# A change to a kernel

A Trainium2 kernel in raw Bass. Each change is traced through the code before it is run; then its result is given, and at the end why.

## The inputs

From the reference program:

~~~python
kernel_name = 'mk_seq_postln_d2_jaxref_r8_e1a34d'
~~~

The reference program's inputs, by name, type and shape:

~~~text
L0_attn_x: float32 [2, 512, 256]
L0_attn_Wq: float32 [256, 256]
L0_attn_Wk: float32 [256, 256]
L0_attn_Wv: float32 [256, 256]
L0_attn_Wo: float32 [256, 256]
L0_ffn_SU_ug: float32 [256]
L0_ffn_SU_dp: float32 [1024]
L0_ffn_Wscale_ug: float32 [2048]
L0_ffn_Wscale_dp: float32 [256]
L0_ffn_W_up: float32 [1024, 256]
L0_ffn_W_gate: float32 [1024, 256]
L0_ffn_W_down: float32 [256, 1024]
L1_attn_w_qkv: float32 [3072, 256]
L1_attn_w_out: float32 [256, 2048]
L1_attn_q_norm_w: float32 [64]
L1_attn_k_norm_w: float32 [64]
L1_ffn_w_gate: float32 [1024, 256]
L1_ffn_w_up: float32 [1024, 256]
L1_ffn_w_down: float32 [256, 1024]
~~~

## The kernel

This version passes the check below. Parts that the changes do not touch are left out, as marked.

~~~python
from contextlib import ExitStack
import numpy as np
import concourse.bass as bass
from concourse import mybir
ALU = mybir.AluOpType
ACT = mybir.ActivationFunctionType
AX = mybir.AxisListType
F32 = mybir.dt.float32
F32R = mybir.dt.float32r
BF16 = mybir.dt.bfloat16
P = 128
B, T, C = 2, 512, 256
KB = C // P
TT = T // P
LN_EPS = 1e-5
H0, HD0 = 16, 16
HG = 4
NHG = H0 // HG
ATTN_THRESHOLD, ATTN_EPS = -0.1, 1e-6
W0_AT = [0, 512, 896, 1152]
W0_COLS = 1280
PART_BLOCKS = [[0], [1], [2, 3]]
PART_AT = [(W0_AT[kbs[0]], sum(T - kb * P for kb in kbs)) for kbs in PART_BLOCKS]
INTER = 1024
NI = INTER // P
KV, REP, HD1 = 8, 4, 64
WIN = 64
NQ = T // WIN
GW = (REP + 1) * HD1
GV = GW + HD1
GN = GW + HD1
RMS_EPS = 1e-6
MASKED = -1e30
NIT = B * KV
TENSOR_PASS = [("turn1q", 4, 1), ("out1", 6, 0), ("turn_p", 5, 0), ("turn1q", 4, 0), ("turn1k", 4), ("proj1", 1, 0),
    ("proj1", 1, 1), ("turn_p", 5, 2), ("turn_p", 5, 1), ("scores1", 4, 0), ("pv1", 5, 0), ("scores1", 4, 1),
    ("proj1", 1, 2), ("turn_p", 5, 3), ("proj1", 1, 3), ("out1", 6, 1), ("pv1", 5, 1)]
SCALAR_PASS = [("turn1q", 4, 1), ("squares", 2), ("turn1k", 4), ("turn1q", 4, 0), ("turn_p", 5, 0), ("turn_p", 5, 1),
    ("proj1", 1, 1), ("turn_p", 5, 2), ("proj1", 1, 0), ("exps", 4, 0), ("pv1", 5, 0), ("exps", 4, 1), ("proj1", 1,
    2), ("wout", 5), ("turn_p", 5, 3), ("proj1", 1, 3), ("exps", 4, 2), ("exps", 4, 3), ("pv1", 5, 1)]
VECTOR_PASS = [("turn1q", 4, 1), ("values1", 2), ("turn1k", 4), ("turn1q", 4, 0), ("rope_sums", 3), ("probs", 5, 3),
    ("maxima", 4, 0), ("maxima", 4, 1), ("square_sums", 2), ("normed", 3), ("pv1", 5, 0), ("maxima", 4, 2), ("maxima",
    4, 3), ("probs", 4, 0), ("probs", 4, 1), ("cosines", 2), ("probs", 4, 2), ("pv1", 5, 1)]
GPSIMD_PASS = [("rms_inverses", 3), ("sines", 2), ("wout", 5)]
PASSES = NIT + max(step[1] for step in TENSOR_PASS + SCALAR_PASS + VECTOR_PASS + GPSIMD_PASS)
OUT_BEHIND = max(step[1] for step in TENSOR_PASS if step[0] == "out1")
EARLY_AT = [NI + 5, NI + 6, NI + 7]
EARLY = len(EARLY_AT)
SLOTS = 3
FLAG = 2
RING = 6
FFN1_CHUNKS = [("ug1", c) for c in range(4)] + [("down1", c) for c in range(2)]
WOUT_FIRST = NIT + 1 - next(step[1] for step in SCALAR_PASS if step[0] == "wout")
CHUNKS = ([("x", 0, "split", "dve"), ("w0", 0, "split", "dve"), ("sel", 0, "copy", "dve"),
           ("sel", 1, "copy", "dve"), ("w0", 1, "split", "dve"), ("x", 1, "split", "dve"),
           ("had", 0, "copy", "dve"), ("down0", 0, "tree", "dve"), ("down0", 1, "tree", "dve")]
          + [("ug0", c, "pair", "dve") for c in range(4)]
          + [("msk", 0, "copy", "dve"), ("eye", 0, "copy", "dve")]
          + [("qkv", g, "split", "pool") for g in range(KV)]
          + [("wout", i, "split", "pool") for i in range(WOUT_FIRST)]
          + [ch + ("split", "pool") for i in range(len(FFN1_CHUNKS))
             for ch in [FFN1_CHUNKS[i]] + [("wout", WOUT_FIRST + i)] * (WOUT_FIRST + i < NIT)])
LOADS = [k for k, ch in enumerate(CHUNKS) if ch[2] != "tree"]
CHUNK_NO = {(name, c): k for k, (name, c, _, _) in enumerate(CHUNKS)}
CHUNK_COLS = {"x": 1024, "w0": 1024, "sel": 1024, "had": P, "down0": 1024, "ug0": 1024, "msk": 1024, "eye": P,
              "qkv": KB * GV, "wout": 512, "ug1": 1024, "down1": 1024}
def counted(k, wanted):
    return sum(1 for ch in CHUNKS[:k + 1] if wanted(ch))
def has(i):
    return 0 <= i < NIT
def program_steps():
    s = [("chunk", ("x", 0)), ("chunk", ("w0", 0)), ("chunk", ("sel", 0)), ("chunk", ("sel", 1)), ("qk0", 0),
         ("chunk", ("w0", 1)), ("stack0", 0, 0), ("v0", 0), ("tree",), ("chunk", ("x", 1)), ("chunk", ("had", 0))]
    for n in range(B * NHG + 1):
        now, last, then = divmod(n, NHG), divmod(n - 1, NHG), divmod(n + 1, NHG)
        if n == 1:
            s.append(("chunk", ("down0", 0)))
        if 2 <= n <= 5:
            s.append(("pair", n - 2))
        for part in range(3):
            if n < B * NHG:
                s.append(("scores0",) + now + (part,))
            if n and part < 2:
                s.append(("pv0",) + last + (part,))
            if n == 1 and part == 0:
                s.append(("prep_down", 0))
        if n == 1:
            s.append(("chunk", ("down0", 1)))
        if 2 <= n <= 5:
            s.append(("chunk", ("ug0", n - 2)))
        if n + 1 < B * NHG:
            if n + 1 == NHG:
# ... lines 93 to 144 left out
STEPS = program_steps()
def post_ln_two_layers(nc, dram, out):
    with ExitStack() as ctx:
        def sem(name):
            return ctx.enter_context(nc.semaphore(name))
        def place(scope, name, shape, dt=F32):
            return scope.enter_context(nc.sbuf_tensor(name, [P] + shape, dt))
        def keep(name, shape, dt=F32):
            return place(ctx, name, shape, dt)
# ... lines 154 to 178 left out
        ri0 = keep("row_inverse0", [TT, HG])
        with ExitStack() as s:
            ug0h = place(s, "ug0_high", [4, 1024], F32R)
            ug0l = place(s, "ug0_low", [4, 1024], F32R)
            dn0h = place(s, "down0_high", [2, 1024], F32R)
            dn0l = place(s, "down0_low", [2, 1024], F32R)
            end_a = nc.sbuf_base
        with ExitStack() as s:
            place(s, "below_tree", [4096], F32)
            tree = place(s, "down_tree", [2, NI, C], F32)
        with ExitStack() as s:
            qn = place(s, "roped", [TT, GN], F32)
            wol = place(s, "wout_low", [2, 2, C], F32R)
            qth = place(s, "q_t_high", [2, NQ, 2, WIN], F32R)
            qtl = place(s, "q_t_low", [2, NQ, 2, WIN], F32R)
            kth = place(s, "k_t_high", [2, T], F32R)
            ktl = place(s, "k_t_low", [2, T], F32R)
            pr = place(s, "probs", [4, 4, P], F32)
            end_b = nc.sbuf_base
        hold_a = keep("place_a", [(max(end_a, end_b) - nc.sbuf_base + 3) // 4])
        with ExitStack() as s:
            wt = place(s, "weights_t", [2, HG, W0_COLS], F32)
            sel = place(s, "selectors", [2, 1024], F32R)
            end_a = nc.sbuf_base
        with ExitStack() as s:
            qkvh = place(s, "qkv_high", [KV, KB * GV], F32R)
            qkvl = place(s, "qkv_low", [KV, KB * GV], F32R)
            end_b = nc.sbuf_base
        with ExitStack() as s:
# ... lines 208 to 230 left out
            pl = place(s, "prep_low", [1024], F32R)
        with ExitStack() as s:
            v1 = place(s, "v1_rows", [5, 2, TT, HD1], F32)
            rot1 = place(s, "rope_cos_part", [TT, GW], F32)
            ssq = place(s, "square_sums", [TT * (REP + 1)], F32)
            rr = place(s, "rms_inverse", [2, TT * (REP + 1)], F32)
            negm = place(s, "minus_max", [4, 4], F32)
            psum1 = place(s, "prob_sums", [4, 4], F32)
            pinv = place(s, "prob_inverse", [4, 4], F32)
            place(s, "until_w0_ends", [(w0_end - nc.sbuf_base) // 4])
            ffn0_at = nc.sbuf_base
            prt = place(s, "probs_t", [4, 512], F32)
            ah = place(s, "out1_t_high", [2, T], F32R)
            al = place(s, "out1_t_low", [2, T], F32R)
            woh = place(s, "wout_high", [2, 2, C], F32R)
            ffn1_at = nc.sbuf_base
            qraw = place(s, "qkv_rows", [2, TT, GV], F32)
            rot2 = place(s, "rope_sin_part", [TT, GW], F32)
            sq = place(s, "squares", [TT, GW], F32)
            cos5 = place(s, "cos_weighted", [TT, GW], F32)
            sin5 = place(s, "sin_weighted", [TT, GW], F32)
        with ExitStack() as s:
            place(s, "below_tables", [(ffn1_at - base_c) // 4])
            ctab = place(s, "cos_sin_table", [2, TT, HD1], F32)
            nw = place(s, "norm_weights", [2, GW], F32)
        ffn_buffers = []
        for layer, at in ((0, ffn0_at), (1, ffn1_at)):
# ... lines 258 to 262 left out
        ps = ctx.enter_context(nc.psum_tensor("psum", [P, 8, 512], F32))
# ... lines 264 to 266 left out
        ch_hi = sem("chunk_high")
        ch_lo = {"dve": sem("chunk_low_dve"), "pool": sem("chunk_low_pool")}
        const_in = {name: sem("in_" + name) for name in
                    ("identity", "sign_ug", "sign_dp", "scale_ug", "scale_dp")}
# ... lines 271 to 274 left out
        tables_in = sem("tables_in")
# ... lines 276 to 284 left out
        xn_done = sem("x_rows_ready")
        hi_done = sem("high_of_bank")
        w_mask = sem("weights0_masked")
        tree_done = sem("tree_done")
        dn_hi = sem("down0_high_done")
        dn_lo = sem("down0_low_done")
        hh_done, hl_done = sem("hidden_high_done"), sem("hidden_low_done")
# ... lines 292 to 294 left out
        qn_done = sem("roped_done")
        v1_done = sem("v1_done")
        mx_done = [sem(f"minus_max_done{c}") for c in range(TT)]
        pr_done = [sem(f"probs_done{c}") for c in range(TT)]
        job = {}
        fills = [0] * 8
        ring_at = [0]
        def chunk_wait(eng, key):
            k = CHUNK_NO[key]
            kind, low = CHUNKS[k][2:]
            if kind != "copy":
                eng.wait_ge(ch_hi, counted(k, lambda c: c[2] != "copy"))
            eng.wait_ge(ch_lo[low], counted(k, lambda c: c[3] == low))
        def emptied(eng, *keys):
            for key in keys:
                bank, n = job[key]
                eng.wait_ge(emptied_[bank], n + 1)
        after_out = {}
        unmarked = []
        hi_no = {}
        block = ctx.enter_context(nc.Block())
        @block.tensor
        def _(pe):
            def claim(key, bank=None):
                if bank is None:
                    bank = ring_at[0] % RING
                    ring_at[0] += 1
                job[key] = (bank, fills[bank])
                if fills[bank]:
                    pe.wait_ge(emptied_[bank], fills[bank])
                fills[bank] += 1
                for out in unmarked:
                    after_out[out] = key
                unmarked.clear()
                return ps[:, bank, :], full[bank]
            def three(o, a, b_, first, last, **kw):
                (ah_, al_), (bh_, bl_) = a, b_
                nc.tensor.matmul(o, ah_, bh_, start=first, stop=False, **kw)
                nc.tensor.matmul(o, ah_, bl_, start=False, stop=False, **kw)
                return nc.tensor.matmul(o, al_, bh_, start=False, stop=last, **kw)
            acc = {}
            def x_ready(layer, b):
                if layer == 0:
                    chunk_wait(pe, ("x", b))
                else:
                    emptied(pe, *[("xt", layer, b, kb) for kb in range(KB)])
            def qk0(b):
                x_ready(0, b)
                chunk_wait(pe, ("w0", 0))
                for z in range(2):
                    for m in range(KB):
                        o, done = claim(("qk0", b, z, m))
                        for kb in range(KB):
                            at = z * C + m * P
                            mm = three(o, (w0h[:, 0, kb, at:at + P], w0l[:, 0, kb, at:at + P]),
                                       (xh[:, b, kb, :], xl[:, b, kb, :]), kb == 0, kb == KB - 1)
                        mm.then_inc(done, 1)
            def v0(b):
                chunk_wait(pe, ("w0", 1))
                for half_ in range(2):
                    o, done = claim(("v0", b, half_))
                    for t2 in range(2):
                        t = 2 * half_ + t2
                        for kb in range(KB):
                            mm = three(o[:, t2 * C:(t2 + 1) * C],
                                       (xh[:, b, kb, t * P:(t + 1) * P], xl[:, b, kb, t * P:(t + 1) * P]),
                                       (w0h[:, 1, kb, 0:C], w0l[:, 1, kb, 0:C]), kb == 0, kb == KB - 1)
                    mm.then_inc(done, 1)
            def stack0(b, hg):
                chunk_wait(pe, ("sel", 1))
                for z in range(2):
                    emptied(pe, ("qk0", b, z, hg // 2))
                    for j2 in range(2):
                        j = (2 * hg + j2) % 4
                        o, done = claim(("stack0", b, hg, z, j2))
                        sv = sel[:].rearrange("p z (j l m) -> p z j l m", j=4, l=2)
                        nc.tensor.matmul(o, sv[:, z, j, 0, :], qkh[:, z, hg // 2, :], start=True, stop=False)
                        nc.tensor.matmul(o, sv[:, z, j, 1, :], qkl[:, z, hg // 2, :], start=False,
                                         stop=True).then_inc(done, 1)
            def scores0(b, hg, part):
                if part == 0:
# ... lines 376 to 402 left out
            def turn0(b, hg):
                emptied(pe, ("pv0", b, hg))
                pe.wait_ge(const_in["identity"], 16)
                o, done = claim(("turn0", b, hg), 7)
                for t in range(TT):
                    mm = nc.tensor.transpose(o[:, t * P:(t + 1) * P], osb[:, t * P:(t + 1) * P], ident[:])
                mm.then_inc(done, 1)
            def at0(b):
                emptied(pe, *[("turn0", b, hg) for hg in range(NHG)])
                for kb in range(KB):
                    o, done = claim(("at0", b, kb))
                    for t in range(TT):
                        mm = nc.tensor.transpose(o[:, t * P:(t + 1) * P], an[:, t, kb * P:(kb + 1) * P], ident[:])
                    mm.then_inc(done, 1)
            def wo0(b):
                emptied(pe, *[("at0", b, kb) for kb in range(KB)])
                for half_ in range(2):
                    o, done = claim(("y", 0, b, half_))
                    for t2 in range(2):
                        t = 2 * half_ + t2
                        for kb in range(KB):
                            mm = three(o[:, t2 * C:(t2 + 1) * C],
                                       (ath[:, kb, t * P:(t + 1) * P], atl[:, kb, t * P:(t + 1) * P]),
                                       (w0h[:, 1, kb, C:2 * C], w0l[:, 1, kb, C:2 * C]), kb == 0, kb == KB - 1)
                    mm.then_inc(done, 1)
            def xt(layer, b):
                pe.wait_ge(xn_done, (layer - 1) * B + b + 1)
                for kb in range(KB):
                    o, done = claim(("xt", layer, b, kb))
                    for t in range(TT):
                        mm = nc.tensor.transpose(o[:, t * P:(t + 1) * P], xn[:, b * TT + t, kb * P:(kb + 1) * P],
                                                 ident[:])
                    mm.then_inc(done, 1)
            def prep_ug(c):
                chunk_wait(pe, ("ug0", c))
                for m in range(KB):
                    o, done = claim(("prep_ug", c, m))
                    nc.tensor.matmul(o, had[:], ph[:, m * 512:(m + 1) * 512], start=True, stop=False)
                    nc.tensor.matmul(o, had[:], pl[:, m * 512:(m + 1) * 512], start=False, stop=True).then_inc(done, 1)
            def prep_down(c):
                chunk_wait(pe, ("had", 0))
                chunk_wait(pe, ("down0", c))
                for m in range(2):
                    o, done = claim(("prep_down", c, m))
                    nc.tensor.matmul(o, had[:], ph[:, m * 512:(m + 1) * 512], start=True, stop=False)
                    nc.tensor.matmul(o, had[:], pl[:, m * 512:(m + 1) * 512], start=False,
                                     stop=True).then_inc(done, 1)
            def ffn(layer, n):
                sg, hf, hh, hl = ffn_buffers[layer]
# ... lines 452 to 487 left out
            def proj1(k, t):
# ... lines 489 to 498 left out
                mm.then_inc(done, 1)
            def turn1k(k):
                pe.wait_ge(qn_done, k + 1)
                o, done = claim(("turn1k", k))
                for t in range(TT):
                    mm = nc.tensor.transpose(o[:, t * P:(t + 1) * P], qn[:, t, REP * HD1:GN], ident[:])
                mm.then_inc(done, 1)
            def turn1q(k, hp):
                pe.wait_ge(qn_done, k + 1)
                o, done = claim(("turn1q", k, hp))
                for t in range(TT):
                    mm = nc.tensor.transpose(o[:, t * P:(t + 1) * P], qn[:, t, hp * P:(hp + 1) * P], ident[:])
                mm.then_inc(done, 1)
            def scores1(k, half_):
# ... lines 513 to 520 left out
                for q4 in range(4):
# ... lines 522 to 524 left out
                    for z, (qt, kt) in enumerate(((qth, kth), (qth, ktl), (qtl, kth))):
                        for h2 in range(2):
                            o, done = banks[h2]
                            mm = nc.tensor.matmul(o[:, at:at + k1 - k0], qt[rows[h2], n, qb, :, :].rearrange("p a w -> p (a w)"),
                                                  kt[rows[h2], n, k0:k1], start=False, stop=z == 2,
                                                  skip_group_check=True)
                            if q4 == 3 and z == 2:
                                mm.then_inc(done, 1)
            def turn_p(k, c):
                pe.wait_ge(pr_done[c], k + 1)
                o, done = claim(("turn1p", k, c))
                for q in range(4):
                    mm = nc.tensor.transpose(o[:, q * P:(q + 1) * P], pr[:, c, q, :], ident[:])
                mm.then_inc(done, 1)
            def pv1(k, half_):
                if half_ == 0:
                    pe.wait_ge(v1_done, k + 1)
                o, done = claim(("pv1", k, half_))
                emptied(pe, ("turn1p", k, 2 * half_), ("turn1p", k, 2 * half_ + 1))
                for q4 in range(4):
                    for h2 in range(2):
                        cols = slice(q4 * P, (q4 + 1) * P)
                        mm = nc.tensor.matmul(o[64 * h2:64 * h2 + 64, cols],
                                              v1[:, k % 5, 1 - q4 % 2, 2 * half_ + q4 // 2, :],
                                              prt[:, 2 * half_ + h2, cols], start=True, stop=True)
                mm.then_inc(done, 1)
            acc1 = {}
            def out1(k, half_):
                b, g = divmod(k, KV)
                if g == 0:
                    acc1[half_] = claim(("y", 2, b, half_), 6 + half_)
                if half_ == 0:
                    chunk_wait(pe, ("wout", k))
                emptied(pe, ("pv1", k, half_))
                o, done = acc1[half_]
                for t2 in range(2):
                    t = 2 * half_ + t2
                    for hp in range(2):
                        mm = three(o[:, t2 * C:(t2 + 1) * C],
                                   (ah[:, hp, t * P:(t + 1) * P], al[:, hp, t * P:(t + 1) * P]),
                                   (woh[:, k % 2, hp, :], wol[:, k % 2, hp, :]),
                                   g == 0 and hp == 0 and t2 == 0, g == KV - 1 and hp == 1,
                                   skip_group_check=True)
                if g == KV - 1:
                    mm.then_inc(done, 1)
                unmarked.append((k, half_))
            in_pass = dict(proj1=proj1, turn1k=turn1k, turn1q=turn1q, scores1=scores1, turn_p=turn_p, pv1=pv1, out1=out1)
            def attn1(k):
                for step, behind, *part in TENSOR_PASS:
                    if has(k - behind):
                        in_pass[step](k - behind, *part)
            do = dict(qk0=qk0, v0=v0, stack0=stack0, scores0=scores0, pv0=pv0, turn0=turn0, at0=at0, wo0=wo0, xt=xt,
                      prep_ug=prep_ug, prep_down=prep_down, ffn=ffn, attn1=attn1)
            for step, *args in STEPS:
                if step in do:
                    do[step](*args)
        def take(eng, key):
            bank, n = job[key]
            eng.wait_ge(full[bank], n + 1)
            return ps[:, bank, :], emptied_[bank]
        def filled(eng, key):
            bank, n = job[key]
            eng.wait_ge(full[bank], n + 1)
        def rows_free(eng, k):
            if k >= 2:
                for read in (ss_done, cos_done, sin_done, v1_done):
                    eng.wait_ge(read, k - 1)
        def raw_chunk(eng, k):
            n = LOADS.index(k)
            eng.wait_ge(ch_in[n % SLOTS], 16 * (n // SLOTS + 1))
            return raw[:, n % SLOTS, 0:CHUNK_COLS[CHUNKS[k][0]]]
        def chunk_target(name, c):
            if name == "x":
                return [a[:, c].rearrange("p k t -> p (k t)") for a in (xh, xl)]
            if name == "w0":
                return [a[:, c].rearrange("p k t -> p (k t)") for a in (w0h, w0l)]
            if name in ("ug0", "down0"):
                return [ph[:], pl[:]]
            if name == "wout":
                return [a[:, c % 2].rearrange("p k t -> p (k t)") for a in (woh, wol)]
            return [a[:, c, :] for a in {"qkv": (qkvh, qkvl), "ug1": (ug1h, ug1l), "down1": (dn1h, dn1l)}[name]]
        @block.sync
        def _(sp):
            def load_chunk(n):
                k = LOADS[n]
                name, c = CHUNKS[k][:2]
                if n >= SLOTS:
                    chunk_wait(sp, CHUNKS[LOADS[n - SLOTS]][:2])
                sp.dma_start(raw[:, n % SLOTS, 0:CHUNK_COLS[name]],
                             dram[name][:, c % KV if name == "wout" else c, :]).then_inc(ch_in[n % SLOTS], 16)
            def load_const(tile, name):
                sp.dma_start(tile[:], dram[name]).then_inc(const_in[name], 16)
            for n in range(SLOTS):
                load_chunk(n)
            sp.dma_start(tree[:, 0].rearrange("p a b -> p (a b)"),
                         dram["down0"].rearrange("p c n -> p (c n)")).then_inc(tree_in, 16)
            load_chunk(SLOTS)
            for tile, name in ((ident, "identity"), (scale_dp, "scale_dp"), (sign_dp, "sign_dp"),
                               (scale_ug, "scale_ug"), (sign_ug, "sign_ug")):
                load_const(tile, name)
            load_chunk(SLOTS + 1)
            sp.dma_start(xn[:, 0:TT, :], dram["x_rows"][:, 0:TT, :]).then_inc(rows_in[0], 16)
            for n in range(SLOTS + 2, len(LOADS)):
                if CHUNKS[LOADS[n]][0] == "msk":
                    chunk_wait(sp, ("ug0", 3))
                    sp.dma_start(xn[:, TT:, :], dram["x_rows"][:, TT:, :]).then_inc(rows_in[1], 16)
                    filled(sp, ("y", 0, B - 1, 1))
                    sp.dma_start(ctab[:], dram["cos_sin"]).then_inc(tables_in, 16)
                    sp.dma_start(nw[:], dram["norm_w"]).then_inc(tables_in, 16)
                load_chunk(n)
            for b in range(B):
                sp.wait_ge(xn_done, 3 * B + b + 1)
                sp.dma_start(out[:, b * TT:(b + 1) * TT, :], xn[:, b * TT:(b + 1) * TT, :]).then_inc(stored, 16)
            sp.wait_ge(stored, 16 * B)
        @block.scalar
        def _(act):
            def high(key, dst, **scale):
                o, _ = take(act, key)
                hi_no[key] = len(hi_no) + 1
                if scale:
                    nc.scalar.activation(dst, o, ACT.Copy, **scale).then_inc(hi_done, 1)
                else:
                    nc.scalar.copy(dst, o).then_inc(hi_done, 1)
            def chunk(key):
                k = CHUNK_NO[key]
                name, c, kind, low = CHUNKS[k]
                if kind == "copy":
                    return
                if kind == "split":
                    src = raw_chunk(act, k)
                elif kind == "pair":
                    act.wait_ge(pair_done, c + 1)
                    src = pair[:]
                else:
                    act.wait_ge(tree_done, 1)
                    src = tree[:, 1, 4 * c:4 * c + 4, :].rearrange("p a b -> p (a b)")
                nc.scalar.copy(chunk_target(name, c)[0], src).then_inc(ch_hi, 1)
            def qk0(b):
                for z in range(2):
                    for m in range(KB):
                        high(("qk0", b, z, m), qkh[:, z, m, :])
            def v0(b):
                act.wait_ge(vaug_zero, 1)
                for half_ in range(2):
                    o, done = take(act, ("v0", b, half_))
                    nc.scalar.copy(vaug[:, 2 * half_:2 * half_ + 2, :, 0:HD0],
                                   o.rearrange("p (t h d) -> p t h d", t=2, h=H0)).then_inc(done, 1)
            def stack0(b, hg):
                for j2 in range(2):
                    o, done = take(act, ("stack0", b, hg, 0, j2))
                    nc.scalar.copy(stk[:, hg % 2, 0, j2, :], o).then_inc(done, 1)
            def scores0(b, hg, part):
                act.wait_ge(bias_set, 1)
                at, w = PART_AT[part]
                for h4 in (0, 2):
                    o, done = take(act, ("scores0", b, hg, part, h4))
                    nc.scalar.activation(wt[:, hg % 2, h4, at:at + w], o[:, 0:w], ACT.Relu,
                                         bias=bias0[:]).then_inc(done, 1)
            def pv0(b, hg, half_):
                if half_ == 0:
                    return
                o, done = take(act, ("pv0", b, hg))
                n = b * NHG + hg
                if n:
                    filled(act, ("turn0",) + divmod(n - 1, NHG))
                nc.scalar.copy(osb[:], o).then_inc(done, 1)
            def at0(b):
                for kb in range(KB):
                    high(("at0", b, kb), ath[:, kb, :])
            def xt(layer, b):
                for kb in range(KB):
                    high(("xt", layer, b, kb), xh[:, b, kb, :])
            def prep_ug(c):
                act.wait_ge(const_in["sign_ug"], 16)
                for m in range(KB):
                    high(("prep_ug", c, m), ug0h[:, c, m * 512:(m + 1) * 512], scale=sign_ug[:, m:m + 1])
            def prep_down(c):
                for m in range(2):
                    emptied(act, ("prep_down", c, m))
                    nc.scalar.copy(dn0h[:, c, m * 512:(m + 1) * 512], dtmp[:, m, :]).then_inc(dn_hi, 1)
            def ffn(layer, n):
                sg, hf, hh, hl = ffn_buffers[layer]
# ... lines 707 to 712 left out
                if layer == 0:
                    act.wait_ge(scales_set, 1)
                kw = dict(scale=scale_ug[:, NI + i:NI + i + 1]) if layer == 0 else {}
                nc.scalar.activation(sg[:, n % 2, :], o, ACT.Silu, **kw).then_inc(done, 1)
                emptied(act, ("ffn", layer, n, 0))
                nc.scalar.copy(hh[:, n % 3, :], hf[:, n % 2, :]).then_inc(hh_done, 1)
            def proj1(k, t):
                rows_free(act, k)
                o, done = take(act, ("proj1", k, t))
                nc.scalar.copy(qraw[:, k % 2, t, :], o[:, 0:GV]).then_inc(done, 1)
            def squares(k):
                for t in range(TT):
                    emptied(act, ("proj1", k, t))
                if k:
                    act.wait_ge(ss_done, k)
                nc.scalar.activation(sq[:], qraw[:, k % 2, :, 0:GW], ACT.Square).then_inc(sq_done, 1)
            def turn1k(k):
                high(("turn1k", k), kth[:, k % 2, :])
            def turn1q(k, hp):
                o, _ = take(act, ("turn1q", k, hp))
                hi_no["turn1q", k, hp] = len(hi_no) + 1
                nc.scalar.copy(qth[:, k % 2, :, hp, :], o.rearrange("p (qb w) -> p qb w", qb=NQ)).then_inc(hi_done, 1)
            def exps(k, c):
                o, done = take(act, ("scores1", k, c))
                act.wait_ge(mx_done[c], k + 1)
                if k:
                    filled(act, ("turn1p", k - 1, c))
                for q in range(4):
                    e = nc.scalar.activation(pr[:, c, q, :], o[:, q * P:(q + 1) * P], ACT.Exp,
                                             bias=negm[:, c, q:q + 1], accum_out=psum1[:, c, q:q + 1])
                e.then_inc(done, 1)
            def turn_p(k, c):
                o, done = take(act, ("turn1p", k, c))
                if k:
                    filled(act, ("pv1", k - 1, c // 2))
                nc.scalar.copy(prt[:, c, :], o).then_inc(done, 1)
            def pv1(k, half_):
                o, _ = take(act, ("pv1", k, half_))
                hi_no[("pv1", k, half_)] = len(hi_no) + 1
                nc.scalar.copy(ah[:, :, half_ * 256:(half_ + 1) * 256].rearrange("p hp (q w) -> p q hp w", q=4),
                               o.rearrange("p (q hp w) -> p q hp w", q=4, hp=2)).then_inc(hi_done, 1)
            def wout(k):
                if k >= 2:
                    for half_ in range(2):
                        filled(act, after_out[k - 2, half_])
                chunk(("wout", k))
            in_pass = dict(proj1=proj1, turn1k=turn1k, turn1q=turn1q, turn_p=turn_p, pv1=pv1, squares=squares,
                            exps=exps, wout=wout)
            def attn1(k):
                for step, behind, *part in SCALAR_PASS:
                    if has(k - behind):
                        in_pass[step](k - behind, *part)
            do = dict(chunk=chunk, qk0=qk0, v0=v0, stack0=stack0, scores0=scores0, pv0=pv0, at0=at0, xt=xt,
                      prep_ug=prep_ug, prep_down=prep_down, ffn=ffn, attn1=attn1)
            for step, *args in STEPS:
# ... lines 768 to 770 left out
        def _(dve):
            links = [0]
            def link(ins):
                links[0] += 1
                ins.then_inc(vlink, 1)
                dve.wait_ge(vlink, links[0])
            def low(key, dst, hi, o=None):
                o_, done = take(dve, key)
                dve.wait_ge(hi_done, hi_no[key])
                nc.vector.tensor_tensor(dst, o_ if o is None else o(o_), hi.bitcast(F32), ALU.subtract).then_inc(
                    done, 1)
            def chunk(key):
                k = CHUNK_NO[key]
                name, c, kind, lo = CHUNKS[k]
                if lo != "dve":
                    return
                if kind == "tree":
                    dve.wait_ge(tree_done, 1)
                    r = tree[:, 1, 4 * c:4 * c + 4, :].rearrange("p a b -> p (a b)")
                elif kind == "pair":
                    dve.wait_ge(pair_done, c + 1)
                    r = pair[:]
                else:
                    r = raw_chunk(dve, k)
                if kind != "copy":
                    dve.wait_ge(ch_hi, counted(k, lambda x: x[2] != "copy"))
                    hi, dst = chunk_target(name, c)
                    last = nc.vector.tensor_tensor(dst, r, hi.bitcast(F32), ALU.subtract)
                elif name == "sel":
                    last = nc.vector.tensor_copy(sel[:, c, :], r)
                elif name == "had":
                    last = nc.vector.tensor_copy(had[:], r)
                elif name == "eye":
                    last = nc.vector.tensor_copy(eye2[:], r)
                else:
                    last = nc.vector.tensor_copy(wmask[:].rearrange("p a b -> p (a b)"), r)
                last.then_inc(ch_lo["dve"], 1)
            def qk0(b):
                for z in range(2):
                    for m in range(KB):
                        low(("qk0", b, z, m), qkl[:, z, m, :], qkh[:, z, m, :])
            def stack0(b, hg):
                for j2 in range(2):
                    o, done = take(dve, ("stack0", b, hg, 1, j2))
                    nc.vector.tensor_copy(stk[:, hg % 2, 1, j2, :], o).then_inc(done, 1)
            def scores0(b, hg, part):
                at, w = PART_AT[part]
                for h4 in (1, 3):
                    o, done = take(dve, ("scores0", b, hg, part, h4))
                    nc.vector.tensor_scalar(wt[:, hg % 2, h4, at:at + w], o[:, 0:w], -ATTN_THRESHOLD, 0.0,
                                            ALU.add, ALU.max).then_inc(done, 1)
            def turn0(b, hg):
                o, done = take(dve, ("turn0", b, hg))
                ov = o.rearrange("p (t h w) -> p t h w", t=TT, h=HG)
                link(nc.vector.tensor_scalar(rs0[:], ov[:, :, :, HD0], ATTN_EPS, None, ALU.add))
                link(nc.vector.reciprocal(ri0[:], rs0[:]))
                nc.vector.tensor_tensor(
                    an[:, :, 64 * hg:64 * hg + 64].rearrange("p t (h d) -> p t h d", h=HG), ov[:, :, :, 0:HD0],
                    ri0[:].rearrange("p t (h a) -> p t h a", a=1).to_broadcast([P, TT, HG, HD0]),
                    ALU.mult).then_inc(done, 1)
            def at0(b):
                for kb in range(KB):
                    low(("at0", b, kb), atl[:, kb, :], ath[:, kb, :])
            def xt(layer, b):
                for kb in range(KB):
                    low(("xt", layer, b, kb), xl[:, b, kb, :], xh[:, b, kb, :])
# ... lines 837 to 857 left out
            def prep_ug(c):
                dve.wait_ge(const_in["sign_ug"], 16)
                for m in range(KB):
                    key = ("prep_ug", c, m)
                    o, done = take(dve, key)
                    dve.wait_ge(hi_done, hi_no[key])
                    cols = slice(m * 512, (m + 1) * 512)
                    nc.vector.scalar_tensor_tensor(out=ug0l[:, c, cols], in0=o, scalar=sign_ug[:, m:m + 1],
                                                   in1=ug0h[:, c, cols].bitcast(F32), op0=ALU.mult,
                                                   op1=ALU.subtract).then_inc(done, 1)
# ... lines 868 to 905 left out
            def values1(k):
# ... lines 907 to 916 left out
                nc.vector.tensor_copy(v1[64:128, slot, 1, :, :], r[0:64, :, GW:GV]).then_inc(v1_done, 1)
            def cosines(k):
                if k:
                    dve.wait_ge(qn_done, k)
                for t in range(TT):
                    emptied(dve, ("proj1", k, t))
                if k == 0:
                    dve.wait_ge(tabs_done, 1)
                nc.vector.tensor_tensor(rot1[:], qraw[:, k % 2, :, 0:GW], cos5[:], ALU.mult).then_inc(cos_done, 1)
            def square_sums(k):
                dve.wait_ge(sq_done, k + 1)
                if k:
                    dve.wait_ge(rr_done, k)
                nc.vector.tensor_reduce(ssq[:].rearrange("p (t h) -> p t h", t=TT),
                                        sq[:].rearrange("p t (h d) -> p t h d", d=HD1), AX.X, ALU.add).then_inc(
                                            ss_done, 1)
            def rope_sums(k):
                dve.wait_ge(cos_done, k + 1)
                dve.wait_ge(sin_done, k + 1)
                nc.vector.tensor_tensor(rot1[:], rot1[:], rot2[:], ALU.add).then_inc(rope_sum, 1)
            def normed(k):
                dve.wait_ge(rope_sum, k + 1)
                dve.wait_ge(rr_done, k + 1)
                if k == 0:
                    filled(dve, ("y", 1, B - 1, 1))
                if k:
                    filled(dve, ("turn1k", k - 1))
                    for hp in range(2):
                        filled(dve, ("turn1q", k - 1, hp))
                inverse = rr[:, k % 2, :].rearrange("p (t h a) -> p t h a", t=TT, a=1)
                nc.vector.tensor_tensor(
# ... lines 948 to 950 left out
                nc.vector.tensor_tensor(
                    qn[:, :, 0:REP * HD1].rearrange("p t (h d) -> p t h d", d=HD1),
                    rot1[:, :, 0:REP * HD1].rearrange("p t (h d) -> p t h d", d=HD1),
                    inverse[:, :, 0:REP, :].to_broadcast([P, TT, REP, HD1]), ALU.mult).then_inc(qn_done, 1)
            def turn1k(k):
                low(("turn1k", k), ktl[:, k % 2, :], kth[:, k % 2, :])
            def turn1q(k, hp):
                low(("turn1q", k, hp), qtl[:, k % 2, :, hp, :], qth[:, k % 2, :, hp, :],
                    lambda o: o.rearrange("p (qb w) -> p qb w", qb=NQ))
            def probs(k, c):
                emptied(dve, ("scores1", k, c))
                link(nc.vector.reciprocal(pinv[:, c, :], psum1[:, c, :]))
                nc.vector.tensor_tensor(pr[:, c], pr[:, c],
                                        pinv[:, c, :].rearrange("p (q a) -> p q a", a=1).to_broadcast([P, 4, P]),
                                        ALU.mult).then_inc(pr_done[c], 1)
            def maxima(k, c):
                o, done = take(dve, ("scores1", k, c))
                nc.vector.tensor_reduce(negm[:, c, :], o.rearrange("p (q w) -> p q w", q=4), AX.X, ALU.max,
                                        negate=True).then_inc(mx_done[c], 1)
            def pv1(k, half_):
                cols = slice(half_ * 256, (half_ + 1) * 256)
                low(("pv1", k, half_), al[:, :, cols].rearrange("p hp (q w) -> p q hp w", q=4),
                    ah[:, :, cols].rearrange("p hp (q w) -> p q hp w", q=4),
                    lambda o: o.rearrange("p (q hp w) -> p q hp w", q=4, hp=2))
            in_pass = dict(turn1k=turn1k, turn1q=turn1q, pv1=pv1, maxima=maxima, probs=probs, cosines=cosines,
                           square_sums=square_sums, normed=normed, values1=values1, rope_sums=rope_sums)
            def attn1(k):
                for step, behind, *part in VECTOR_PASS:
                    if has(k - behind):
                        in_pass[step](k - behind, *part)
            do = dict(chunk=chunk, qk0=qk0, stack0=stack0, scores0=scores0, turn0=turn0, at0=at0, xt=xt, ln=ln,
                      prep_ug=prep_ug, prep_down=prep_down, ffn=ffn, rope_tables=rope_tables, attn1=attn1)
            nc.vector.memset(bias0[:], -ATTN_THRESHOLD).then_inc(bias_set, 1)
            nc.vector.memset(vaug[:], 0.0).then_inc(vaug_zero, 1)
            dve.wait_ge(vaug_zero, 1)
            nc.vector.memset(vaug[:, :, :, HD0:HD0 + 1], 1.0).then_inc(vaug_set, 1)
            def tree_step():
                for name in ("scale_ug", "scale_dp"):
                    dve.wait_ge(const_in[name], 16)
                nc.vector.tensor_scalar(scale_ug[:], scale_ug[:], float(C) ** -0.5, None, ALU.mult)
                nc.vector.tensor_scalar(scale_dp[:], scale_dp[:], float(INTER) ** -0.5, None,
                                        ALU.mult).then_inc(scales_set, 1)
# ... lines 993 to 997 left out
        def _(pool):
            links = [0]
            def link(ins):
                links[0] += 1
                ins.then_inc(plink, 1)
                pool.wait_ge(plink, links[0])
            def tree_step():
                pool.wait_ge(tree_in, 16)
                for n, st in enumerate((4, 2, 1)):
                    a = tree[:, n % 2].rearrange("p (g z s) c -> p g z (s c)", z=2, s=st)
                    o = tree[:, 1 - n % 2].rearrange("p (g z s) c -> p g z (s c)", z=2, s=st)
                    nc.gpsimd.tensor_tensor(o[:, :, 0, :], a[:, :, 0, :], a[:, :, 1, :], ALU.add)
                    last = nc.gpsimd.tensor_tensor(o[:, :, 1, :], a[:, :, 0, :], a[:, :, 1, :], ALU.subtract)
                    if st > 1:
                        link(last)
                last.then_inc(tree_done, 1)
            def pair_step(c):
                if c:
                    chunk_wait(pool, ("ug0", c - 1))
                else:
                    pool.wait_ge(dn_lo, 4)
                r = raw_chunk(pool, CHUNK_NO["ug0", c])
                nc.gpsimd.tensor_tensor(pair[:, 0:512], r[:, 0:512], r[:, 512:1024], ALU.add)
                nc.gpsimd.tensor_tensor(pair[:, 512:1024], r[:, 0:512], r[:, 512:1024], ALU.subtract).then_inc(
                    pair_done, 1)
            def chunk(key):
                k = CHUNK_NO[key]
                name, c, kind, lo = CHUNKS[k]
                if lo != "pool":
                    return
                hi, dst = chunk_target(name, c)
                r = raw_chunk(pool, k)
                pool.wait_ge(ch_hi, counted(k, lambda x: x[2] != "copy"))
                nc.gpsimd.tensor_tensor(dst, r, hi.bitcast(F32), ALU.subtract).then_inc(ch_lo["pool"], 1)
            def scores0(b, hg, part):
                emptied(pool, *[("scores0", b, hg, part, h4) for h4 in range(HG)])
                for kb in PART_BLOCKS[part]:
                    w = wt[:, hg % 2, :, W0_AT[kb]:W0_AT[kb] + P]
                    nc.gpsimd.affine_select(w, w, pattern=[[0, HG], [1, P]], compare_op=ALU.is_ge, fill=0.0, base=0,
                                            channel_multiplier=-1).then_inc(w_mask, 1)
            def prep_down(c):
                for m in range(2):
                    cols = slice(m * 512, (m + 1) * 512)
                    pool.wait_ge(dn_hi, 2 * c + m + 1)
                    nc.gpsimd.tensor_tensor(dn0l[:, c, cols], dtmp[:, m, :], dn0h[:, c, cols].bitcast(F32),
                                            ALU.subtract).then_inc(dn_lo, 1)
            def ln(layer, b):
                pool.wait_ge(ln_var, layer * B + b + 1)
                link(nc.gpsimd.tensor_scalar(var_eps[:], mv[:, :, 1], LN_EPS, None, ALU.add))
                nc.gpsimd.tensor_tensor(rstd[:], var_eps[:], half[:, 0:TT], ALU.pow).then_inc(ln_rstd, 1)
            def sines(k):
                for t in range(TT):
                    emptied(pool, ("proj1", k, t))
                if k:
                    pool.wait_ge(rope_sum, k)
                else:
                    pool.wait_ge(tabs_done, 1)
                rv = qraw[:, k % 2, :, 0:GW].rearrange("p t (h z d) -> p t h z d", h=REP + 1, z=2)
                sv = sin5[:].rearrange("p t (h z d) -> p t h z d", h=REP + 1, z=2)
                ov = rot2[:].rearrange("p t (h z d) -> p t h z d", h=REP + 1, z=2)
                for z in range(2):
                    last = nc.gpsimd.tensor_tensor(ov[:, :, :, z, :], rv[:, :, :, 1 - z, :], sv[:, :, :, z, :], ALU.mult)
                last.then_inc(sin_done, 1)
            def rms_inverses(k):
                pool.wait_ge(ss_done, k + 1)
                if k >= 2:
                    pool.wait_ge(qn_done, k - 1)
                r = rr[:, k % 2, :]
                link(nc.gpsimd.tensor_scalar(r, ssq[:], 1.0 / HD1, RMS_EPS, ALU.mult, ALU.add))
                nc.gpsimd.tensor_tensor(r, r, half[:], ALU.pow).then_inc(rr_done, 1)
            def wout(k):
                chunk(("wout", k))
            in_pass = dict(sines=sines, rms_inverses=rms_inverses, wout=wout)
            def attn1(k):
                for step, behind, *part in GPSIMD_PASS:
                    if has(k - behind):
                        in_pass[step](k - behind, *part)
            do = dict(tree=tree_step, pair=pair_step, chunk=chunk, scores0=scores0, prep_down=prep_down, ln=ln, attn1=attn1)
            nc.gpsimd.memset(half[:], -0.5).then_inc(half_set, 1)
            pool.wait_ge(half_set, 1)
            for step, *args in STEPS:
                if step in do:
                    do[step](*args)
def constants():
    f = np.float32
# ... lines 1083 to 1085 left out
    for j in range(4):
        for par in range(2):
            for copy in range(4):
                for i in range(HD0):
                    row, col = HD0 * (2 * j + par) + i, 64 * par + HD0 * copy + i
                    sel[row, 0, j, copy % 2, col] = 1.0
                    sel[row, 1, j, copy // 2, col] = float(HD0) ** -0.5
    q, j = np.arange(WIN)[:, None], np.arange(P)[None, :]
    near = (j > q) & (j <= q + WIN)
# ... lines 1095 to 1097 left out
    msk[:, 0] = np.tile(np.concatenate([first] + [plain] * 7, axis=1), (2, 1))
    eye = np.zeros((P, 1, P), f)
    eye[:, 0] = np.tile(np.eye(WIN, dtype=f), (2, 2))
# ... lines 1101 to 1113 left out
def kernel(L0_attn_x, L0_attn_Wq, L0_attn_Wk, L0_attn_Wv, L0_attn_Wo, L0_ffn_SU_ug, L0_ffn_SU_dp, L0_ffn_Wscale_ug,
# ... lines 1115 to 1119 left out
    def k_rows(w):
        w = a(w).T
        return w.reshape(w.shape[0] // P, P, w.shape[1]).transpose(1, 0, 2)
    def up_gate(up, gate):
        w = np.stack([k_rows(up), k_rows(gate)], axis=2)
        w = w.reshape(P, KB, 2, 4, 2, P).transpose(0, 3, 1, 4, 2, 5)
        return w.reshape(P, 4, 1024)
# ... lines 1127 to 1156 left out
    for name, v in arrays.items():
        v = np.ascontiguousarray(v)
        feed["in_" + name] = v
        dram[name] = nc.dram_tensor("in_" + name, v.shape, mybir.dt.from_np(v.dtype), kind="ExternalInput").ap()
    out = nc.dram_tensor("out", (B, T, C), F32, kind="ExternalOutput").ap()
# ... lines 1162 to 1165 left out
~~~

## The check

Each version is built for the chip and then run in the instruction-level simulator with its race detector on. The run must end, and the outputs must be finite and agree with the reference within bounds. A version can fail by a data race, a semaphore race, a deadlock, NaN or inf, wrong values, a read of memory that it has not written, or a refusal by the build. The simulator fills memory that was never written with NaN and refuses most reads of bytes that still belong to an earlier tile.

## Change 1, to the kernel above

~~~diff
--- before.py
+++ after.py
@@ -39,9 +39,9 @@
     ("proj1", 1, 1), ("turn_p", 5, 2), ("proj1", 1, 0), ("exps", 4, 0), ("pv1", 5, 0), ("exps", 4, 1), ("proj1", 1,
     2), ("wout", 5), ("turn_p", 5, 3), ("proj1", 1, 3), ("exps", 4, 2), ("exps", 4, 3), ("pv1", 5, 1)]
 VECTOR_PASS = [("turn1q", 4, 1), ("values1", 2), ("turn1k", 4), ("turn1q", 4, 0), ("rope_sums", 3), ("probs", 5, 3),
-    ("maxima", 4, 0), ("maxima", 4, 1), ("square_sums", 2), ("normed", 3), ("pv1", 5, 0), ("maxima", 4, 2), ("maxima",
-    4, 3), ("probs", 4, 0), ("probs", 4, 1), ("cosines", 2), ("probs", 4, 2), ("pv1", 5, 1)]
-GPSIMD_PASS = [("rms_inverses", 3), ("sines", 2), ("wout", 5)]
+    ("maxima", 4, 0), ("maxima", 4, 1), ("square_sums", 2), ("normed", 3), ("maxima", 4, 2), ("maxima",
+    4, 3), ("probs", 4, 0), ("probs", 4, 1), ("cosines", 2), ("probs", 4, 2)]
+GPSIMD_PASS = [("rms_inverses", 3), ("sines", 2)]
 PASSES = NIT + max(step[1] for step in TENSOR_PASS + SCALAR_PASS + VECTOR_PASS + GPSIMD_PASS)
 OUT_BEHIND = max(step[1] for step in TENSOR_PASS if step[0] == "out1")
 EARLY_AT = [NI + 5, NI + 6, NI + 7]
@@ -57,9 +57,9 @@
           + [("ug0", c, "pair", "dve") for c in range(4)]
           + [("msk", 0, "copy", "dve"), ("eye", 0, "copy", "dve")]
           + [("qkv", g, "split", "pool") for g in range(KV)]
-          + [("wout", i, "split", "pool") for i in range(WOUT_FIRST)]
-          + [ch + ("split", "pool") for i in range(len(FFN1_CHUNKS))
-             for ch in [FFN1_CHUNKS[i]] + [("wout", WOUT_FIRST + i)] * (WOUT_FIRST + i < NIT)])
+          + [("wout", i, "single", "pool") for i in range(WOUT_FIRST)]
+          + [ch for i in range(len(FFN1_CHUNKS))
+             for ch in [FFN1_CHUNKS[i] + ("split", "pool")] + [("wout", WOUT_FIRST + i, "single", "pool")] * (WOUT_FIRST + i < NIT)])
 LOADS = [k for k, ch in enumerate(CHUNKS) if ch[2] != "tree"]
 CHUNK_NO = {(name, c): k for k, (name, c, _, _) in enumerate(CHUNKS)}
 CHUNK_COLS = {"x": 1024, "w0": 1024, "sel": 1024, "had": P, "down0": 1024, "ug0": 1024, "msk": 1024, "eye": P,
@@ -188,7 +188,6 @@
             tree = place(s, "down_tree", [2, NI, C], F32)
         with ExitStack() as s:
             qn = place(s, "roped", [TT, GN], F32)
-            wol = place(s, "wout_low", [2, 2, C], F32R)
             qth = place(s, "q_t_high", [2, NQ, 2, WIN], F32R)
             qtl = place(s, "q_t_low", [2, NQ, 2, WIN], F32R)
             kth = place(s, "k_t_high", [2, T], F32R)
@@ -240,9 +239,8 @@
             place(s, "until_w0_ends", [(w0_end - nc.sbuf_base) // 4])
             ffn0_at = nc.sbuf_base
             prt = place(s, "probs_t", [4, 512], F32)
-            ah = place(s, "out1_t_high", [2, T], F32R)
-            al = place(s, "out1_t_low", [2, T], F32R)
-            woh = place(s, "wout_high", [2, 2, C], F32R)
+            a1 = place(s, "out1_t", [2, T], F32)
+            wo1 = place(s, "wout_t", [2, 2, C], F32)
             ffn1_at = nc.sbuf_base
             qraw = place(s, "qkv_rows", [2, TT, GV], F32)
             rot2 = place(s, "rope_sin_part", [TT, GW], F32)
@@ -304,7 +302,8 @@
             kind, low = CHUNKS[k][2:]
             if kind != "copy":
                 eng.wait_ge(ch_hi, counted(k, lambda c: c[2] != "copy"))
-            eng.wait_ge(ch_lo[low], counted(k, lambda c: c[3] == low))
+            if kind != "single":
+                eng.wait_ge(ch_lo[low], counted(k, lambda c: c[3] == low and c[2] != "single"))
         def emptied(eng, *keys):
             for key in keys:
                 bank, n = job[key]
@@ -560,11 +559,9 @@
                 for t2 in range(2):
                     t = 2 * half_ + t2
                     for hp in range(2):
-                        mm = three(o[:, t2 * C:(t2 + 1) * C],
-                                   (ah[:, hp, t * P:(t + 1) * P], al[:, hp, t * P:(t + 1) * P]),
-                                   (woh[:, k % 2, hp, :], wol[:, k % 2, hp, :]),
-                                   g == 0 and hp == 0 and t2 == 0, g == KV - 1 and hp == 1,
-                                   skip_group_check=True)
+                        mm = nc.tensor.matmul(o[:, t2 * C:(t2 + 1) * C], a1[:, hp, t * P:(t + 1) * P], wo1[:, k % 2, hp, :],
+                                              start=g == 0 and hp == 0 and t2 == 0, stop=g == KV - 1 and hp == 1,
+                                              skip_group_check=True)
                 if g == KV - 1:
                     mm.then_inc(done, 1)
                 unmarked.append((k, half_))
@@ -601,7 +598,7 @@
             if name in ("ug0", "down0"):
                 return [ph[:], pl[:]]
             if name == "wout":
-                return [a[:, c % 2].rearrange("p k t -> p (k t)") for a in (woh, wol)]
+                return [wo1[:, c % 2].rearrange("p k t -> p (k t)")]
             return [a[:, c, :] for a in {"qkv": (qkvh, qkvl), "ug1": (ug1h, ug1l), "down1": (dn1h, dn1l)}[name]]
         @block.sync
         def _(sp):
@@ -650,7 +647,7 @@
                 name, c, kind, low = CHUNKS[k]
                 if kind == "copy":
                     return
-                if kind == "split":
+                if kind in ("split", "single"):
                     src = raw_chunk(act, k)
                 elif kind == "pair":
                     act.wait_ge(pair_done, c + 1)
@@ -747,10 +744,9 @@
                     filled(act, ("pv1", k - 1, c // 2))
                 nc.scalar.copy(prt[:, c, :], o).then_inc(done, 1)
             def pv1(k, half_):
-                o, _ = take(act, ("pv1", k, half_))
-                hi_no[("pv1", k, half_)] = len(hi_no) + 1
-                nc.scalar.copy(ah[:, :, half_ * 256:(half_ + 1) * 256].rearrange("p hp (q w) -> p q hp w", q=4),
-                               o.rearrange("p (q hp w) -> p q hp w", q=4, hp=2)).then_inc(hi_done, 1)
+                o, done = take(act, ("pv1", k, half_))
+                nc.scalar.copy(a1[:, :, half_ * 256:(half_ + 1) * 256].rearrange("p hp (q w) -> p q hp w", q=4),
+                               o.rearrange("p (q hp w) -> p q hp w", q=4, hp=2)).then_inc(done, 1)
             def wout(k):
                 if k >= 2:
                     for half_ in range(2):
@@ -967,12 +963,7 @@
                 o, done = take(dve, ("scores1", k, c))
                 nc.vector.tensor_reduce(negm[:, c, :], o.rearrange("p (q w) -> p q w", q=4), AX.X, ALU.max,
                                         negate=True).then_inc(mx_done[c], 1)
-            def pv1(k, half_):
-                cols = slice(half_ * 256, (half_ + 1) * 256)
-                low(("pv1", k, half_), al[:, :, cols].rearrange("p hp (q w) -> p q hp w", q=4),
-                    ah[:, :, cols].rearrange("p hp (q w) -> p q hp w", q=4),
-                    lambda o: o.rearrange("p (q hp w) -> p q hp w", q=4, hp=2))
-            in_pass = dict(turn1k=turn1k, turn1q=turn1q, pv1=pv1, maxima=maxima, probs=probs, cosines=cosines,
+            in_pass = dict(turn1k=turn1k, turn1q=turn1q, maxima=maxima, probs=probs, cosines=cosines,
                            square_sums=square_sums, normed=normed, values1=values1, rope_sums=rope_sums)
             def attn1(k):
                 for step, behind, *part in VECTOR_PASS:
@@ -1023,7 +1014,7 @@
             def chunk(key):
                 k = CHUNK_NO[key]
                 name, c, kind, lo = CHUNKS[k]
-                if lo != "pool":
+                if lo != "pool" or kind == "single":
                     return
                 hi, dst = chunk_target(name, c)
                 r = raw_chunk(pool, k)
@@ -1065,9 +1056,7 @@
                 r = rr[:, k % 2, :]
                 link(nc.gpsimd.tensor_scalar(r, ssq[:], 1.0 / HD1, RMS_EPS, ALU.mult, ALU.add))
                 nc.gpsimd.tensor_tensor(r, r, half[:], ALU.pow).then_inc(rr_done, 1)
-            def wout(k):
-                chunk(("wout", k))
-            in_pass = dict(sines=sines, rms_inverses=rms_inverses, wout=wout)
+            in_pass = dict(sines=sines, rms_inverses=rms_inverses)
             def attn1(k):
                 for step, behind, *part in GPSIMD_PASS:
                     if has(k - behind):
~~~

### Trace

1. Hunks in order.
 - `VECTOR_PASS` loses both `pv1` entries and `GPSIMD_PASS` loses `wout`.
 - `CHUNKS`: `wout` becomes kind `"single"`, low still `"pool"`.
 - `wol` (4096 bytes) is removed beside `qn`.
 - `ah`, `al`, `woh` become `a1`, `wo1`, both F32. `ffn1_at` follows them.
 - `chunk_wait` skips `ch_lo` for `"single"` and leaves singles out of its count.
 - `out1`: `three` becomes one fp32 matmul into banks 6 and 7.
 - `chunk_target("wout")` has one target. The ACT `chunk` accepts `"single"`.
 - ACT `pv1` increments `done` instead of `hi_done`; DVE `pv1` is gone.
 - The Pool `chunk` returns on `"single"`; Pool `wout` is gone.

2. Chunk counting. Does any count go out of step? ACT runs `nc.scalar.copy(chunk_target(name, c)[0], src).then_inc(ch_hi, 1)` for every non-copy chunk, and `counted(k, lambda c: c[2] != "copy")` still counts singles. Pool increments `ch_lo["pool"]` only for `qkv`, `ug1` and `down1`. The count `c[3] == low and c[2] != "single"` gives 8 after the eight qkv chunks, 9 for `ug1` 0 and 10 for `ug1` 1, with the wouts between them contributing nothing. These agree.

3. Raw slots. `load_chunk(n)` waits for chunk n-3. For a wout that is only `ch_hi`, and ACT is now the only reader of that slot. For a split it still waits for both readers. `ch_in[n % SLOTS]` therefore gets its next 16 only after the slot's readers are past their wait. Closed by `chunk_wait(sp, CHUNKS[LOADS[n - SLOTS]][:2])`.

4. `hi_done`. `hi_no` numbers keys by `len(hi_no) + 1`. The pv1 entry and its increment leave together, so the numbers of `turn1k` and `turn1q` stay equal to the increments.

5. pv1 bank release. `take(act, ("pv1", k, half_))` returns `emptied_[bank]`, and the ACT copy increments it once per fill, as DVE did. `out1` waits with `emptied(pe, ("pv1", k, half_))`, which now means that `a1` is written. The next claim waits for the same value.

6. Reuse of `a1`. At pass 10, ACT pv1(5,0) writes columns 0 to 255. out1(4,0) read them and stands before pv1(5,0) in `TENSOR_PASS`. out1(4,1), reading 256 to 511, stands before pv1(5,1). Matmuls complete in program order, by the Trainium skill's TensorE page, so the `full` wait covers both reads. The first `a1` read, out1(0,0) at pass 6, follows pass 5's copy.

7. Reuse of `wo1`. `wout(k)` keeps `filled(act, after_out[k - 2, half_])`, and `out1` at half 0 keeps `chunk_wait(pe, ("wout", k))`. ACT writes slot k%2 at pass k+5 and the read is at pass k+6. The matmul operands are both F32 in SBUF with a 256-column output in half a bank. Start is set only on the first write of banks 6 and 7, so the second half of the bank finds its bits clear and overwrites.

8. Waits that left with DVE pv1: `full` of pv1 and `hi_done`. Was `v1` protected by them? At pass 7 DVE `values1(5)` writes slot 0, read by pv1(0) at pass 5. Before it in pass 7, DVE `turn1q(3, 1)` waits for a PE result of pass 7, which is later than pv1(0,1). That covers pass 7, and for k=15 at pass 17 `has(13)` also holds. The Pool wout waits protected `wol`, `raw` and Pool's read of `woh`; `sines` and `rms_inverses` have their own waits.

9. Place A. With `wol` gone the second scope is 6144+8192+8192+4096+4096+8192 = 38912 bytes. The first is 2*16384+2*8192 = 49152, so `hold_a` is unchanged.

10. Place C. Before, from `ffn0_at`: `prt` 8192, `ah` 4096, `al` 4096, `woh` 4096, so `ffn1_at = ffn0_at + 20480`. After: 8192+4096+4096 = 16384. Everything from `ffn1_at` on (`qraw`, `ctab`, `nw`) moves down 4096 bytes. What lives at `ffn0_at` and upward? `ffn_buffers` for layer 0 starts there. Its allocation lines are left out, but the uses show `sg[:, n % 2, :]`, `hf[:, n % 2, :]`, `hh[:, n % 3, :]` of 512 columns, and `hl` is the low partner of `hh`. With 4-byte elements that is 4096+4096+6144+6144 = 20480 bytes, exactly the old distance. In that order `hl` spans 14336 to 20480, so slots 1 and 2 lie at 16384 to 20480, now over `ffn1_at`.

11. Are the layer 0 FFN buffers alive together with what lies at `ffn1_at`? `qraw` slot 0 covers 16384 to 22528, with row block t=0 at 16384 to 17920, t=1 to 19456 and t=2 to 20992. `EARLY_AT = [NI + 5, NI + 6, NI + 7]` is 13, 14, 15, inside the B*NI = 16 FFN steps, and `EARLY` is 3. The use of these in `program_steps` is left out, but DVE `normed(0)`, pass 3, holds `filled(dve, ("y", 1, B - 1, 1))`. That wait is needed where earlier passes run before the last layer 0 FFN output is complete. `proj1(0, t)` is pass 1, thus around step 14.

12. Ordering of the overlap. ACT `proj1(0, t)` waits for `rows_free` (nothing for k<2) and its own PE result, then writes `qraw[:, 0, t, :]`. Nothing there waits for PE to finish reads of FFN hidden slots that come after that result, nor for DVE to finish its last writes of them. FFN step 13 uses slot 1 and step 14 slot 2, and `FLAG = 2` suggests that the down product trails. ACT's write to 16384 to 20480 then meets the DVE write or PE read of `hl` slots 1 and 2 without a semaphore. If it lands between them, the last FFN products also take qkv rows as low parts.

13. The same range for the tables. `ctab` (2048 bytes) and `nw` (2560) sit at 16384 to 20992. SP issues them after `filled(sp, ("y", 0, B - 1, 1))`, on the premise that only w0-era data was there. The place of `rope_tables` in the steps is left out. If it follows the first FFN steps, DVE's `hl` writes of slots 1 and 2 also overwrite the tables or meet the DMA unordered. This is a second path, not needed for the first.

14. Weighing. Counts, releases and operands of the split-to-single change hold. The fault is the moved `ffn1_at`: the removed 4096 bytes were also the tail of the layer 0 FFN buffers. Two tenants live at once in unordered engines is first a data race; wrong values would follow from the same overlap. The uncertain part is the unseen sizes and step order, though 20480 matching exactly supports the reading. Forecast: a data race in SBUF between layer 0 FFN low parts and the `qraw` or table bytes.

Verdict before the run: it fails with a data race (chance of passing: 14 in 100).

### Result

The version failed with a data race.

~~~text
RaceCondition: Single-core race (core 0)
WRITE(hidden_low0) without proper synchronization with prior op WRITE(cos_sin_table) that updates tables_in to 16, but this WRITE only waited on tables_in >= 0. The prior op is SDMA packets on HWDGE queue of SP (qSPDynamicHW) engines 0,1,2,3,4,5,6,7,8,9,10,11,12,13,14,15 (#19 on engine 0).
Prior Instruction I-4745 :  SP DMACopy wait:S[bank1_full]>=28 out=[dt.float32@cos_sin_table_set:[[512, 128], [1, 512]]] in=[dt.float32@in_cos_sin_set:[[512, 128], [1, 512]]] queue=qSPDynamicHW mode=Copy oob_is_err=True cce_op=AluOpType.bypass single_packet=False ant_dge_precooked=True  update:S[tables_in]+=16
Current Instruction I-6978 : DVE TensorTensor wait:S[hidden_high_done]>=2 out=[dt.float32r@hidden_low0_set+512:[[1536, 128], [1, 512]]] in=[dt.float32@hidden0_set+512:[[1024, 128], [1, 512]], dt.float32@hidden_high0_set+512:[[1536, 128], [1, 512]]] op=AluOpType.subtract  update:S[hidden_low_done]++1
~~~

## Trying a fix

Steps 10 and 13 found it: the DVE write to `hidden_low0_set+512` is slot 1 of `hl`, and the earlier SP write to `cos_sin_table_set`, incrementing `tables_in` by 16, is `ctab` at the lowered `ffn1_at`. The repair must restore the missing 4096 bytes below `ffn1_at`; an added wait would leave both tenants sharing live bytes.

~~~diff
--- before.py
+++ after.py
@@ -242,4 +242,5 @@
             a1 = place(s, "out1_t", [2, T], F32)
             wo1 = place(s, "wout_t", [2, 2, C], F32)
+            place(s, "until_ffn0_ends", [2 * 2 * C], F32)
             ffn1_at = nc.sbuf_base
             qraw = place(s, "qkv_rows", [2, TT, GV], F32)
~~~

The spacer puts `ffn1_at` back at `ffn0_at + 20480`, so `ctab`, `nw`, `qraw` and the layer 1 buffers return to their passing places and place C keeps its old total. In place A the moved tiles are still written only after `normed(0)` and its wait on the last layer 0 output. `wo1` now lies 4096 bytes lower than `woh` did, but pass 5 writes it, also behind that wait. The risk left is a hidden semaphore fault in the single-chunk path, whose printed counts agree. Chance of passing: 88 in 100.

The patched version passed the check.

The pass confirms that 4096 bytes below `ffn1_at` remove the overlap; the patched version was not run on a chip. The patch cures the fault and adds no wait. The try's "must" is too strict: another layout that keeps the tables, `qraw` and everything else in use at that time off the live layer 0 FFN buffers could also do. Whether a wait alone could serve depends on when `rope_tables` reads the tables and when the early passes run, which the left-out lines decide. It gives up the 4096 bytes that dropping `al` freed in place C, now an unused spacer, and keeps the single fp32 matmul and the dropped low parts. The printed lines show no other place to mend. How steps 11 and 12 would have ended was not tested.

## Why change 1 failed

Live bytes shared by two unordered engines, at least one of them writing, need a wait that orders the accesses or disjoint addresses. Before the change the addresses alone protected these lines: 8192+3·4096 = 20480 bytes held the layer 0 FFN set. The Trainium skill's DMA page says that data has landed only at the full semaphore count. A chip could be harmed: DVE had not waited for the tables, so one write could destroy the tables or the low parts.

The trace in hindsight. Step 10 decided it, with the 20480 against 16384 sum and slot 1 at 16384. Step 13 named the reported pair, though it called it "a second path, not needed for the first". The message confirms the sizes of step 10 for three buffers; their order stays likely. Steps 11 and 12, on `qraw` against FFN steps 13 and 14, rested on left-out step order and on a guess about when the down product runs. No run reported that race, and in the patched version `qraw` starts 20480 bytes above `ffn0_at` again, so that overlap is absent there. Step 13 left open when the tables are loaded against the `hl` writes; the message shows a write of slot 1 with no wait on the tables' load.

To carry over. When a buffer is removed or shrunk in a layout whose next address also serves as the end of another scope's buffers, recompute both scopes in bytes and check who is live over everything that moved down.
